# A change to a kernel

A Trainium2 kernel in Tile for eight cores. Each change is traced through the code before it is run; then its result is given, and at the end why.

## The inputs

From the reference program:

~~~python
kernel_name = 'mk_cond_resid_d2_seqx_r2_710a6b'
~~~

The reference program's inputs, by name, type and shape, before any split over the cores:

~~~text
x: bfloat16 [8, 512, 512]
cond_1024: bfloat16 [8, 512]
mask_Bx1x1xS_ff0: bfloat16 [8, 1, 1, 512]
L0_cond_c_attn_w: bfloat16 [512, 1536]
L0_cond_c_attn_b: bfloat16 [1536]
L0_cond_c_proj_w: bfloat16 [512, 512]
L0_cond_c_proj_b: bfloat16 [512]
L0_cond_uk_w: bfloat16 [512, 512]
L0_cond_uk_b: bfloat16 [512]
L0_cond_uv_w: bfloat16 [512, 512]
L0_cond_uv_b: bfloat16 [512]
L1_cond_Wx: bfloat16 [512, 512]
L1_cond_Wh: bfloat16 [512, 512]
L1_cond_b: bfloat16 [512]
~~~

## The kernel

This version passes the check below.

~~~python
import concourse.bass as bass
from concourse import mybir
from concourse.libnrt import PhysicalAddress, logical_to_physical_core_id
from concourse.masks import make_identity
from concourse.kernels.custom_comms.operand import get_peer_info
BF = mybir.dt.bfloat16
F32 = mybir.dt.float32
ACT = mybir.ActivationFunctionType
ALU = mybir.AluOpType
ENG = mybir.EngineType
RANKS = ("core_a", "core_b", "hbm")
T, D, H, HD = 512, 512, 16, 32
L = 8
C = T // L
E = 48
W = 4
GROUPS = [(0, 0, 32), (0, 32, 48), (1, 0, 32), (1, 32, 48), (0, 48, 64), (1, 48, 64)]
def input_shard_spec():
    return {
        "x": (RANKS, None, None),
        "cond_1024": (RANKS, None),
        "mask_Bx1x1xS_ff0": (RANKS, None, None, None),
    }
def to_rank0(arm):
    first = arm.logical - arm.logical % 8
    pa = PhysicalAddress.from_phys(
        logical_to_physical_core_id(first, arm.node_id_4), node_id=arm.node_id_4
    )
    return get_peer_info(arm.pa, pa)
def from_ranks(arm):
    total = 0
    for r in range(1, 8):
        pa = PhysicalAddress.from_phys(
            logical_to_physical_core_id(arm.logical + r, arm.node_id_4), node_id=arm.node_id_4
        )
        total += bin(get_peer_info(pa, arm.pa).peer_dma_mask).count("1")
    return total
class Plan:
    LAT = {"PE": 200, "ACT": 180, "DVE": 110, "POOL": 110}
    def __init__(self, rings):
        self.rings, self.tasks = rings, []
    def add(self, eng, deps, emit, take=None, free=None, at=0, bias=0):
        t = dict(eng=eng, deps=[d for d in deps if d is not None], emit=emit, take=take, free=free, at=at, bias=bias,
                 i=len(self.tasks), users=[])
        for d in t["deps"]:
            d["users"].append(t)
        self.tasks.append(t)
        return t
    def order(self):
        for t in reversed(self.tasks):
            t["tail"] = min(t["eng"].values()) + t["bias"] + max([u["tail"] + 190 for u in t["users"]], default=0)
        free = {}
        taken = {r: [] for r in self.rings}
        left, out = list(self.tasks), []
        while left:
            best = None
            for t in left:
                if any("end" not in d for d in t["deps"]):
                    continue
                ready0 = t["at"]
                if t["take"]:
                    old = taken[t["take"]]
                    n = len(old) - self.rings[t["take"]]
                    if n >= 0:
                        if "freed" not in old[n]:
                            continue
                        ready0 = max(ready0, old[n]["freed"] + 180)
                for e, dur in t["eng"].items():
                    ready = max([ready0] + [d["end"] + (self.LAT[d["on"]] if d["on"] != e else 60 if e == "DVE" else 0)
                                            for d in t["deps"]])
                    start = max(ready, free.get(e, 0))
                    key = (start + (0 if len(t["eng"]) == 1 else dur // 8), -t["tail"], t["i"])
                    if best is None or key < best[0]:
                        best = (key, t, e, start, dur)
            _, t, e, start, dur = best
            t["on"], t["start"], t["end"] = e, start, start + dur
            free[e] = t["end"]
            if t["take"]:
                taken[t["take"]].append(t)
            if t["free"] is not None:
                t["free"]["freed"] = t["end"]
            left.remove(t)
            out.append(t)
        return out
def kernel(tc, ins, outs):
    nc = tc.nc
    x, out = ins["x"], outs[0]
    scale = float(HD) ** -0.5
    with (
        tc.sbuf_pool(name="const", bufs=1) as cp,
        tc.sbuf_pool(name="work", bufs=2) as wp,
    ):
        vec = cp.tile([32, 128], BF, name="vec")
        x_sb = cp.tile([128, 4, D], BF, name="x_sb")
        wq, wk, wv, wo, wx, wh, uk, uv = (
            cp.tile([128, 4, 512], BF, name=n) for n in ("wq", "wk", "wv", "wo", "wx", "wh", "uk", "uv"))
        bv = cp.tile([128, 512], BF, name="bv")
        img = cp.tile([128, 512], BF, name="img")
        ca = ins["L0_cond_c_attn_w"].rearrange("(k p) e -> p k e", p=128)
        cab = ins["L0_cond_c_attn_b"]
        rows = lambda ap, n: ap.rearrange("(r p) -> r p", r=n)
        tiled = lambda n: ins[n].rearrange("(k p) e -> p k e", p=128)
        nc.sync.dma_start(out=x_sb[:, 0, :], in_=x[0, 0:128, :])
        nc.scalar.dma_start(out=vec[0:8, :], in_=rows(cab[0:1024], 8))
        nc.sync.dma_start(out=wq[:], in_=ca[:, :, 0:512])
        nc.scalar.dma_start(out=vec[24:28, :], in_=rows(ins["mask_Bx1x1xS_ff0"][0, 0, 0, :], 4))
        nc.sync.dma_start(out=wk[:], in_=ca[:, :, 512:1024])
        nc.scalar.dma_start(out=vec[12:16, :], in_=rows(ins["L0_cond_uk_b"], 4))
        nc.scalar.dma_start(out=vec[16:20, :], in_=rows(ins["L0_cond_uv_b"], 4))
        nc.scalar.dma_start(out=vec[28:32, :], in_=rows(ins["cond_1024"][0, :], 4))
        nc.sync.dma_start(out=x_sb[:, 1, :], in_=x[0, 128:256, :])
        nc.gpsimd.dma_start(out=vec[8:12, :], in_=rows(ins["L0_cond_c_proj_b"], 4))
        nc.gpsimd.dma_start(out=vec[20:24, :], in_=rows(ins["L1_cond_b"], 4))
        nc.sync.dma_start(out=wv[:], in_=ca[:, :, 1024:1536])
        nc.scalar.dma_start(out=img[:], in_=ins["cond_1024"][0, :].partition_broadcast(128))
        nc.sync.dma_start(out=uk[:], in_=tiled("L0_cond_uk_w"))
        nc.scalar.dma_start(out=bv[:], in_=cab[1024:1536].partition_broadcast(128))
        nc.sync.dma_start(out=uv[:], in_=tiled("L0_cond_uv_w"))
        nc.sync.dma_start(out=x_sb[:, 2:4, :], in_=x[0, 256:512, :].rearrange("(b p) d -> p b d", p=128))
        nc.sync.dma_start(out=wo[:], in_=tiled("L0_cond_c_proj_w"))
        nc.sync.dma_start(out=wx[:], in_=tiled("L1_cond_Wx"))
        nc.sync.dma_start(out=wh[:], in_=tiled("L1_cond_Wh"))
        zero = cp.tile([128, 512], BF, name="zero")
        nc.vector.memset(zero[:], 0.0)
        ident = cp.tile([128, 128], BF, name="ident")
        make_identity(nc, ident[:])
        v_aug = cp.tile([128, 4, H, HD + 1], BF, name="v_aug")
        nc.gpsimd.memset(v_aug[:, :, :, HD : HD + 1], 1.0)
        bm = cp.tile([128, 4, H], BF, name="bm")
        nc.gpsimd.memset(bm[:], 1.0)
        nc.gpsimd.affine_select(out=bm[:], in_=bm[:], pattern=[[128, 4], [-32, H]],
                                compare_op=ALU.is_ge, fill=0.0, base=0, channel_multiplier=1)
        nc.gpsimd.affine_select(out=bm[:], in_=bm[:], pattern=[[-128, 4], [32, H]],
                                compare_op=ALU.is_ge, fill=0.0, base=31, channel_multiplier=-1)
        vi = cp.tile([H, 2, 2, 4, HD + 1], BF, name="vi")
        nc.gpsimd.memset(vi[:], 0.0)
        hot = cp.tile([H, 4, 2, 2], BF, name="hot")
        nc.gpsimd.memset(hot[:], 0.0)
        nc.gpsimd.affine_select(out=hot[:], in_=hot[:], pattern=[[-4, 4], [-2, 2], [-1, 2]],
                                compare_op=ALU.not_equal, fill=1.0, base=0, channel_multiplier=1)
        st = [cp.tile([128, 4, C + 1], BF, name=f"st{i}") for i in range(W)]
        nc.gpsimd.memset(st[0][:], 0.0)
        nc.gpsimd.memset(st[1][:], 0.0)
        cols = cp.tile([128, 32], F32, name="cols")
        xT = cp.tile([128, 4, T], BF, name="xT")
        qT = cp.tile([128, 4, T], BF, name="qT")
        kT = cp.tile([128, 4, T], BF, name="kT")
        ki = cp.tile([128, 4, H], BF, name="ki")
        imgc = cp.tile([128, 8], F32, name="imgc")
        x1T = cp.tile([128, 4, 2, C, 4], BF, name="x1T")
        xwT = cp.tile([128, 4, 2, C, 4], BF, name="xwT")
        hst = cp.tile([128, 4, 2, C, 4], BF, name="hst")
        rz = cp.tile([128, 4, 2, 2, 4], F32, name="rz")
        Y = [cp.tile([4 * (c1 - c0), 8, D], BF, name=f"Y{i}") for i, (_, c0, c1) in enumerate(GROUPS)]
        BQ, BK, BP, BUK, BUV, B1, MK, IM = (slice(4 * i, 4 * i + 4) for i in range(8))
        def evac(eng, dst, src, b=None, n=128):
            if eng == "DVE":
                if b is None:
                    nc.vector.tensor_copy(out=dst, in_=src)
                else:
                    bias = cols[:, b].unsqueeze(2)
                    if len(dst.shape) == 4:
                        bias = bias.unsqueeze(3)
                    nc.vector.tensor_tensor(out=dst, in0=src, in1=bias.to_broadcast(list(dst.shape)), op=ALU.add)
            elif b is None:
                nc.scalar.activation(out=dst, in_=src, func=ACT.Copy)
            else:
                for m in range(4):
                    nc.scalar.activation(out=dst[:, m], in_=src[:, m], func=ACT.Identity,
                                         bias=cols[:, b.start + m : b.start + m + 1])
        ps_s = tc.psum_pool(name="ps_s", bufs=2)
        ps_a = tc.psum_pool(name="ps_a", bufs=2)
        ps_m = tc.psum_pool(name="ps_m", bufs=2)
        ALL = {ENG.PE, ENG.Activation, ENG.DVE, ENG.Pool}
        with tc.manual_schedule(engines=ALL), ps_m as pm:
            with ps_s as psS, ps_a as psA:
                plan = Plan({"mm": 2, "s": 2, "acc": 2, "pr": 6})
                add = plan.add
                tl = {}
                def mm_tile(key, shape, dt=F32):
                    tl[key] = pm.tile(shape, dt, name="mm", tag="mm")
                    return tl[key]
                def warm():
                    p = pm.tile([128, 512], F32, name="mm", tag="mm")
                    for _ in range(8):
                        nc.tensor.matmul(p[:], lhsT=zero[:, 0:128], rhs=zero[:], start=True, stop=True)
                def t_vectors():
                    def a(e):
                        p = mm_tile("vec", [128, 32], BF)
                        nc.tensor.transpose(p[:], vec[:], ident[0:32, 0:32])
                    def b(e):
                        nc.vector.tensor_copy(out=cols[:], in_=tl["vec"][:])
                        for i in range(W):
                            nc.vector.tensor_copy(out=st[i][:, :, 0], in_=cols[:, IM])
                    ta = add({"PE": 70}, [], a, take="mm", at=4000)
                    return add({"DVE": 340}, [ta], b, free=ta)
                X_AT = [2600, 6600, 12500, 12500]
                def t_xt(tb):
                    t = slice(tb * 128, tb * 128 + 128)
                    def a(e):
                        p = mm_tile(("xt", tb), [128, 4, 128], BF)
                        for k in range(4):
                            nc.tensor.transpose(p[:, k, :], x_sb[:, tb, k * 128 : k * 128 + 128], ident[:])
                    ta = add({"PE": 260}, [], a, take="mm", at=X_AT[tb])
                    return add({"DVE": 331, "ACT": 478}, [ta], lambda e: evac(e, xT[:, :, t], tl["xt", tb][:]), free=ta)
                def t_qk(tb, w, dst, b, at, dep):
                    t = slice(tb * 128, tb * 128 + 128)
                    def a(e):
                        p = mm_tile((b.start, tb), [128, 4, 128])
                        for m in range(4):
                            for k in range(4):
                                nc.tensor.matmul(p[:, m, :], lhsT=w[:, k, m * 128 : m * 128 + 128], rhs=xT[:, k, t],
                                                 start=(m == 0 and k == 0), stop=(k == 3), skip_group_check=True)
                    ta = add({"PE": 900}, [dep], a, take="mm", at=at)
                    return add({"DVE": 602, "ACT": 640}, [ta, vecs], lambda e: evac(e, dst[:, :, t], tl[b.start, tb][:], b), free=ta)
                def t_v(tb, dep):
                    t = slice(tb * 128, tb * 128 + 128)
                    def a(e):
                        p = mm_tile(("v", tb), [128, H, HD])
                        for k in range(4):
                            nc.tensor.matmul(p[:], lhsT=xT[:, k, t], rhs=wv[:, k, :], start=(k == 0), stop=(k == 3))
                    def b(e):
                        nc.vector.tensor_tensor(out=v_aug[:, tb, :, 0:HD], in0=tl["v", tb][:],
                                                in1=bv[:].rearrange("p (h d) -> p h d", d=HD), op=ALU.add)
                    ta = add({"PE": 900}, [dep], a, take="mm", at=9000)
                    return add({"DVE": 602}, [ta], b, free=ta)
                def t_image():
                    junk = wp.tile([128, 512], BF, name="junk")
                    last = []
                    for i, (w, b, at) in enumerate(((uk, BUK, 10500), (uv, BUV, 12000))):
                        ts = []
                        for j in range(4):
                            def a(e, w=w, i=i, j=j):
                                nc.vector.tensor_tensor_reduce(
                                    out=junk[:], in0=w[:, j, :], in1=img[:], scale=1.0, scalar=0.0,
                                    op0=ALU.mult, op1=ALU.add, accum_out=imgc[:, 4 * i + j : 4 * i + j + 1])
                            ts.append(add({"DVE": 620}, [vecs], a, at=at))
                        def c(e, i=i, b=b):
                            nc.vector.tensor_tensor(out=imgc[:, 4 * i : 4 * i + 4], in0=imgc[:, 4 * i : 4 * i + 4],
                                                    in1=cols[:, b], op=ALU.add)
                            if i == 0:
                                nc.vector.tensor_tensor(out=ki[:], in0=bm[:],
                                                        in1=imgc[:, 0:4].unsqueeze(2).to_broadcast([128, 4, H]), op=ALU.mult)
                        last.append(add({"DVE": 80 if i else 220}, ts, c))
                    dv = wp.tile([128, 4, 128], BF, name="dv")
                    def d(e):
                        for g in range(4):
                            nc.vector.tensor_scalar(out=dv[:, g, :], in0=ident[:], scalar1=imgc[:, 4 + g : 5 + g],
                                                    scalar2=None, op0=ALU.mult)
                    def m(e):
                        p = mm_tile("vi", [H, 4, 2, 2, HD])
                        for g in range(4):
                            nc.tensor.matmul(p[:, g], lhsT=bm[:, g, :], rhs=dv[:, g, :], start=(g == 0), stop=True,
                                             skip_group_check=True)
                    def f(e):
                        for a in range(2):
                            nc.vector.tensor_copy(out=vi[:, a, :, :, 0:HD], in_=tl["vi"][:, :, a].rearrange("p g r d -> p r g d"))
                            nc.vector.tensor_copy(out=vi[:, a, :, :, HD], in_=hot[:, :, a].rearrange("p g r -> p r g"))
                    td = add({"DVE": 650}, [last[1]], d)
                    tm = add({"PE": 240}, [td], m, take="mm")
                    return last[0], add({"DVE": 800}, [tm], f, free=tm)
                def t_image_scores(tb, q):
                    t = slice(tb * 128, tb * 128 + 128)
                    def a(e):
                        p = mm_tile(("psi", tb), [H, 128])
                        for g in range(4):
                            nc.tensor.matmul(p[:], lhsT=ki[:, g, :], rhs=qT[:, g, t], start=(g == 0), stop=(g == 3))
                    def b(e):
                        tl["pimg", tb] = wp.tile([H, 128], BF, name="pimg", bufs=4)
                        nc.scalar.activation(out=tl["pimg", tb][:], in_=tl["psi", tb][:], func=ACT.Exp, scale=scale)
                    ta = add({"PE": 240}, [q, imk], a, take="mm")
                    return add({"ACT": 160}, [ta], b, free=ta)
                def t_unit(tb, a, j, q, k, v, first):
                    t, kk = slice(tb * 128, tb * 128 + 128), slice(j * 128, j * 128 + 128)
                    def sc(e):
                        s = tl["s", tb, a, j] = psS.tile([128, 2, 4, 128], F32, name="s")
                        for g in range(4):
                            for r in range(2):
                                o = 32 * (2 * a + r)
                                nc.tensor.matmul(s[:, r, g, :], lhsT=kT[o : o + 32, g, kk], rhs=qT[o : o + 32, g, t],
                                                 start=True, stop=True, skip_group_check=True)
                    def ex(e):
                        pr = tl["p", tb, a, j] = wp.tile([128, 2, 4, 128], BF, name="pr", bufs=6)
                        nc.scalar.activation(out=pr[:], in_=tl["s", tb, a, j][:], func=ACT.Exp, scale=scale,
                                             bias=cols[:, MK.start + j : MK.start + j + 1])
                    def di(e):
                        pr = tl["p", tb, a, j]
                        nc.gpsimd.affine_select(out=pr[:], in_=pr[:], pattern=[[0, 8], [1, 128]],
                                                compare_op=ALU.is_ge, fill=0.0, base=0, channel_multiplier=-1)
                    def pv(e):
                        if first:
                            tl["acc", tb, a] = psA.tile([128, 512], F32, name="acc")
                        o = tl["acc", tb, a][:, 0 : 8 * (HD + 1)].rearrange("p (r g d) -> p r g d", r=2, g=4)
                        for r in range(2):
                            for g in range(4):
                                nc.tensor.matmul(o[:, r, g, :], lhsT=tl["p", tb, a, j][:, r, g, :],
                                                 rhs=v_aug[:, j, 4 * g + 2 * a + r, :],
                                                 start=(first and r == 0 and g == 0), stop=False, skip_group_check=True)
                    ts = add({"PE": 260}, [q, k], sc, take="s")
                    te = add({"ACT": 1000}, [ts], ex, take="pr", free=ts)
                    td = add({"POOL": 1040}, [te], di) if j == tb else te
                    tp = add({"PE": 215}, [td, v, prev_pv[0]], pv, take="acc" if first else None, free=te)
                    prev_pv[0] = tp
                    return tp
                def t_finish(tb, a, acc, pvs, pimg):
                    def m(e):
                        nc.tensor.matmul(tl["acc", tb, a][:, 0 : 8 * (HD + 1)], lhsT=tl["pimg", tb][:],
                                         rhs=vi[:, a].rearrange("p r g d -> p (r g d)"),
                                         start=False, stop=True, skip_group_check=True)
                    def n(e):
                        if ("ctx", tb) not in tl:
                            tl["ctx", tb] = wp.tile([128, 4, 2, 2, HD], BF, name="ctx")
                        o = tl["acc", tb, a][:, 0 : 8 * (HD + 1)].rearrange("p (r g d) -> p r g d", r=2, g=4)
                        nc.vector.reciprocal(out=rz[:, tb, a], in_=o[:, :, :, HD])
                        nc.vector.tensor_tensor(out=tl["ctx", tb][:, :, a].rearrange("p g r d -> p r g d"), in0=o[:, :, :, 0:HD],
                                                in1=rz[:, tb, a].unsqueeze(3).to_broadcast([128, 2, 4, HD]), op=ALU.mult)
                    tm = add({"PE": 135}, [pvs, pimg, imv], m)
                    return add({"DVE": 500}, [tm], n, free=acc)
                def t_flip(tb, deps):
                    def m(e):
                        p = mm_tile(("ct", tb), [128, 4, 128], BF)
                        for g in range(4):
                            nc.tensor.transpose(p[:, g, :], tl["ctx", tb][:, g].rearrange("p a r d -> p (a r d)"), ident[:])
                    def n(e):
                        tl["cT", tb] = wp.tile([128, 4, 128], BF, name="ctxT")
                        evac(e, tl["cT", tb][:], tl["ct", tb][:])
                    tm = add({"PE": 260}, deps, m, take="mm")
                    return add({"DVE": 331, "ACT": 478}, [tm], n, free=tm)
                uvc = lambda ap: ap.rearrange("p (c u v) -> p u c v", u=2, v=4)
                def t_proj(tb, dep):
                    cc = slice(tb * 16, tb * 16 + 16)
                    def m(e):
                        p = mm_tile(("pp", tb), [128, 4, 2, 64])
                        for m in range(4):
                            o = p[:, m].rearrange("p u (c v) -> p u c v", v=4)
                            for k in range(4):
                                nc.tensor.matmul(o, lhsT=wo[:, k, m * 128 : m * 128 + 128], rhs=uvc(tl["cT", tb][:, k, :]),
                                                 start=(m == 0 and k == 0), stop=False, skip_group_check=True)
                            nc.tensor.matmul(o, lhsT=x_sb[:, tb, m * 128 : m * 128 + 128], rhs=uvc(ident[:]),
                                             start=False, stop=True, skip_group_check=True)
                    tm = add({"PE": 1100}, [dep], m, take="mm", at=14500)
                    dst = x1T[:, :, :, cc, :].rearrange("p m u c v -> p m u (c v)")
                    return add({"DVE": 602, "ACT": 640}, [tm, vecs], lambda e: evac(e, dst, tl["pp", tb][:], BP), free=tm)
                def t_xw(tb, dep):
                    cc = slice(tb * 16, tb * 16 + 16)
                    def m(e):
                        p = mm_tile(("pw", tb), [128, 4, 2, 64])
                        for m in range(4):
                            for k in range(4):
                                nc.tensor.matmul(p[:, m], lhsT=wx[:, k, m * 128 : m * 128 + 128],
                                                 rhs=x1T[:, k, :, cc, :].rearrange("p u c v -> p u (c v)"),
                                                 start=(m == 0 and k == 0), stop=(k == 3), skip_group_check=True)
                    tm = add({"PE": 900}, [dep], m, take="mm", at=16500)
                    dst = xwT[:, :, :, cc, :].rearrange("p m u c v -> p m u (c v)")
                    return add({"DVE": 602, "ACT": 640}, [tm, vecs], lambda e: evac(e, dst, tl["pw", tb][:], B1), free=tm)
                def before(w, s, k, c0, c1):
                    return st[w][:, k, c0:c1] if s == 0 else hst[:, k, (s - 1) // 4, c0:c1, (s - 1) % 4]
                def after(w, s, km, c0, c1):
                    if s == L - 1 and w < W - 1:
                        return st[w + 1][:, km, c0 + 1 : c1 + 1]
                    return hst[:, km, s // 4, c0:c1, s % 4]
                def t_step0(s, dep):
                    def m(e):
                        p = mm_tile(("h", s), [128, 4, E])
                        nc.tensor.matmul(p[:], lhsT=ident[:], rhs=xwT[:, :, s // 4, 0:E, s % 4], start=True, stop=False,
                                         skip_group_check=True)
                        for k in range(4):
                            for m in range(4):
                                nc.tensor.matmul(p[:, m], lhsT=wh[:, k, m * 128 : m * 128 + 128], rhs=before(0, s, k, 0, E),
                                                 start=False, stop=(k == 3), skip_group_check=True)
                    def n(e):
                        nc.scalar.activation(out=after(0, s, slice(0, 4), 0, E), in_=tl["h", s][:], func=ACT.Tanh)
                    tm = add({"PE": 560}, [dep], m, take="mm", at=18500)
                    return add({"ACT": 220}, [tm], n, free=tm)
                for _ in range(2):
                    warm()
                vecs = t_vectors()
                prev_pv = [None]
                xts = [t_xt(tb) for tb in range(4)]
                qs = [t_qk(tb, wq, qT, BQ, 4300, xts[tb]) for tb in range(4)]
                ks = [t_qk(tb, wk, kT, BK, 5900, xts[tb]) for tb in range(4)]
                vs = [t_v(tb, xts[tb]) for tb in range(4)]
                imk, imv = t_image()
                isc = [t_image_scores(tb, qs[tb]) for tb in range(4)]
                last = None
                for tb in range(4):
                    halves = []
                    for a in range(2):
                        pvs = [t_unit(tb, a, j, qs[tb], ks[j], vs[j], j == tb) for j in [tb, *range(tb)]]
                        halves.append(t_finish(tb, a, pvs[0], pvs[-1], isc[tb]))
                    x1 = t_proj(tb, t_flip(tb, halves))
                    xw = t_xw(tb, x1)
                    if tb == E // 16 - 1:
                        last = xw
                        for s in range(L):
                            last = t_step0(s, last)
                for t in plan.order():
                    t["emit"](t["on"])
            def rows_out(g, p, part):
                u, c0, c1 = GROUPS[g]
                n = 4 * (c1 - c0)
                src = x1T if part == 0 else hst
                for k in range(4):
                    nc.tensor.matmul(p[0:n, k, :], lhsT=src[:, k, u, c0:c1, :].rearrange("p c v -> p (c v)"), rhs=ident[:],
                                     start=(part == 0 and k == 0), stop=(part == 1), skip_group_check=True)
            with tc.psum_pool(name="ps_h", bufs=2) as ph:
                for w in range(1, W):
                    c0, c1 = (E, C) if w == W - 1 else (0, C)
                    for s in range(L):
                        halves = [ph.tile([128, 2, C], F32, name=f"ph{i}") for i in range(2)]
                        def mm(m, k):
                            nc.tensor.matmul(halves[m // 2][:, m % 2, c0:c1], lhsT=wh[:, k, m * 128 : m * 128 + 128],
                                             rhs=before(w, s, k, c0, c1), start=False, stop=(k == 3), skip_group_check=True)
                        for i in range(2):
                            nc.tensor.matmul(halves[i][:, :, c0:c1], lhsT=ident[:], rhs=xwT[:, 2 * i : 2 * i + 2, s // 4, c0:c1, s % 4],
                                             start=True, stop=False, skip_group_check=True)
                        todo = []
                        if w == W - 2 and s == 4:
                            todo = [0, 1]
                        if w == W - 1 and s in (0, 4):
                            todo = [2, 3] if s == 0 else [4]
                        for g in todo:
                            p = ph.tile([128, 4, 128], F32, name="py")
                            rows_out(g, p, 0)
                            rows_out(g, p, 1)
                            n = 4 * (GROUPS[g][2] - GROUPS[g][1])
                            nc.vector.tensor_copy(out=Y[g][:, 0, :], in_=p[0:n].rearrange("p k d -> p (k d)"))
                        for m, k in ((0, 0), (0, 1), (1, 0), (1, 1), (2, 0), (2, 1)):
                            mm(m, k)
                        for m, k in ((0, 2), (0, 3), (1, 2), (1, 3)):
                            mm(m, k)
                        nc.scalar.activation(out=after(w, s, slice(0, 2), c0, c1), in_=halves[0][:, :, c0:c1], func=ACT.Tanh)
                        for m, k in ((3, 0), (3, 1), (2, 2), (2, 3), (3, 2), (3, 3)):
                            mm(m, k)
                        nc.scalar.activation(out=after(w, s, slice(2, 4), c0, c1), in_=halves[1][:, :, c0:c1], func=ACT.Tanh)
                        if w == W - 2 and s == L - 1:
                            nc.vector.tensor_copy(out=hst[:, :, 1, 0:E, 3], in_=st[W - 1][:, :, 1 : E + 1])
                p = ph.tile([128, 4, 128], F32, name="py")
                rows_out(5, p, 0)
                rows_out(5, p, 1)
                nc.vector.tensor_copy(out=Y[5][:, 0, :], in_=p[0:64].rearrange("p k d -> p (k d)"))
        rowsv = out.rearrange("b (c u v) d -> u c v b d", u=2, v=4)
        NG = len(GROUPS)
        with tc.collective(replica_groups=[list(range(8))], shared_outs=[y[:, 1:8, :] for y in Y], sems=NG) as cc:
            for arm in tc.SwitchCoreId([ENG.Pool, ENG.SP, ENG.Activation], n=256):
                if arm.logical % 8:
                    to = to_rank0(arm)
                    for i in range(NG):
                        cc.remote_dma(Y[i][:, arm.logical % 8, :], Y[i][:, 0, :], remote_sem=cc.sems[i],
                                      pid=to.peer_pid, routing_id=to.peer_routing_id, dma_engine_mask=to.peer_dma_mask)
                else:
                    cc.wait_entry_barrier(synchronizes=[])
                    for i, (u, c0, c1) in enumerate(GROUPS):
                        cc.wait_inc(cc.sems[i], from_ranks(arm), acquire=[Y[i][:, 1:8, :]])
                        for v in range(4):
                            eng = nc.scalar if i == NG - 1 and v % 2 else nc.sync
                            eng.dma_start(out=rowsv[u, c0:c1, v], in_=Y[i][:].rearrange("(c v) b d -> v c b d", v=4)[v])
~~~

## The check

Each version is built for the chip and then run in the instruction-level simulator with its race detector on. The run must end, and the outputs must be finite and agree with the reference within bounds. A version can fail by a data race, a semaphore race, a deadlock, NaN or inf, wrong values, a read of memory that it has not written, or a refusal by the build. The simulator fills memory that was never written with NaN and refuses most reads of bytes that still belong to an earlier tile. Tile gives a tile its slot at its first write; tiles of one tag take their slots in the order in which the code first writes them, while other ready work may be reordered; a deadlock over slots is found when the kernel is built.

## Change 1, to the kernel above

~~~diff
--- before.py
+++ after.py
@@ -14,7 +14,9 @@
 C = T // L
 E = 48
 W = 4
-GROUPS = [(0, 0, 32), (0, 32, 48), (1, 0, 32), (1, 32, 48), (0, 48, 64), (1, 48, 64)]
+V = 2
+U = L // V
+GROUPS = [(u, 0, E) for u in range(U)] + [(u, E, C) for u in range(U)]
 def input_shard_spec():
     return {
         "x": (RANKS, None, None),
@@ -36,7 +38,7 @@
         total += bin(get_peer_info(pa, arm.pa).peer_dma_mask).count("1")
     return total
 class Plan:
-    LAT = {"PE": 200, "ACT": 180, "DVE": 110, "POOL": 110}
+    LAT = {"PE": 210, "ACT": 190, "DVE": 130, "POOL": 130}
     def __init__(self, rings):
         self.rings, self.tasks = rings, []
     def add(self, eng, deps, emit, take=None, free=None, at=0, bias=0):
@@ -147,11 +149,11 @@
         kT = cp.tile([128, 4, T], BF, name="kT")
         ki = cp.tile([128, 4, H], BF, name="ki")
         imgc = cp.tile([128, 8], F32, name="imgc")
-        x1T = cp.tile([128, 4, 2, C, 4], BF, name="x1T")
-        xwT = cp.tile([128, 4, 2, C, 4], BF, name="xwT")
-        hst = cp.tile([128, 4, 2, C, 4], BF, name="hst")
+        x1T = cp.tile([128, 4, U, C, V], BF, name="x1T")
+        xwT = cp.tile([128, 4, U, C, V], BF, name="xwT")
+        hst = cp.tile([128, 4, U, C, V], BF, name="hst")
         rz = cp.tile([128, 4, 2, 2, 4], F32, name="rz")
-        Y = [cp.tile([4 * (c1 - c0), 8, D], BF, name=f"Y{i}") for i, (_, c0, c1) in enumerate(GROUPS)]
+        Y = [cp.tile([V * (c1 - c0), 8, D], BF, name=f"Y{i}") for i, (_, c0, c1) in enumerate(GROUPS)]
         BQ, BK, BP, BUK, BUV, B1, MK, IM = (slice(4 * i, 4 * i + 4) for i in range(8))
         def evac(eng, dst, src, b=None, n=128):
             if eng == "DVE":
@@ -211,7 +213,7 @@
                             for k in range(4):
                                 nc.tensor.matmul(p[:, m, :], lhsT=w[:, k, m * 128 : m * 128 + 128], rhs=xT[:, k, t],
                                                  start=(m == 0 and k == 0), stop=(k == 3), skip_group_check=True)
-                    ta = add({"PE": 900}, [dep], a, take="mm", at=at)
+                    ta = add({"PE": 1060}, [dep], a, take="mm", at=at)
                     return add({"DVE": 602, "ACT": 640}, [ta, vecs], lambda e: evac(e, dst[:, :, t], tl[b.start, tb][:], b), free=ta)
                 def t_v(tb, dep):
                     t = slice(tb * 128, tb * 128 + 128)
@@ -222,7 +224,7 @@
                     def b(e):
                         nc.vector.tensor_tensor(out=v_aug[:, tb, :, 0:HD], in0=tl["v", tb][:],
                                                 in1=bv[:].rearrange("p (h d) -> p h d", d=HD), op=ALU.add)
-                    ta = add({"PE": 900}, [dep], a, take="mm", at=9000)
+                    ta = add({"PE": 1060}, [dep], a, take="mm", at=9000)
                     return add({"DVE": 602}, [ta], b, free=ta)
                 def t_image():
                     junk = wp.tile([128, 512], BF, name="junk")
@@ -296,10 +298,10 @@
                                 nc.tensor.matmul(o[:, r, g, :], lhsT=tl["p", tb, a, j][:, r, g, :],
                                                  rhs=v_aug[:, j, 4 * g + 2 * a + r, :],
                                                  start=(first and r == 0 and g == 0), stop=False, skip_group_check=True)
-                    ts = add({"PE": 260}, [q, k], sc, take="s")
+                    ts = add({"PE": 300}, [q, k], sc, take="s")
                     te = add({"ACT": 1000}, [ts], ex, take="pr", free=ts)
                     td = add({"POOL": 1040}, [te], di) if j == tb else te
-                    tp = add({"PE": 215}, [td, v, prev_pv[0]], pv, take="acc" if first else None, free=te)
+                    tp = add({"PE": 300}, [td, v, prev_pv[0]], pv, take="acc" if first else None, free=te)
                     prev_pv[0] = tp
                     return tp
                 def t_finish(tb, a, acc, pvs, pimg):
@@ -326,43 +328,50 @@
                         evac(e, tl["cT", tb][:], tl["ct", tb][:])
                     tm = add({"PE": 260}, deps, m, take="mm")
                     return add({"DVE": 331, "ACT": 478}, [tm], n, free=tm)
-                uvc = lambda ap: ap.rearrange("p (c u v) -> p u c v", u=2, v=4)
+                uvc = lambda ap: ap.rearrange("p (c u v) -> p u c v", u=U, v=V)
                 def t_proj(tb, dep):
                     cc = slice(tb * 16, tb * 16 + 16)
                     def m(e):
-                        p = mm_tile(("pp", tb), [128, 4, 2, 64])
+                        p = mm_tile(("pp", tb), [128, 4, U, 16 * V])
                         for m in range(4):
-                            o = p[:, m].rearrange("p u (c v) -> p u c v", v=4)
+                            o = p[:, m].rearrange("p u (c v) -> p u c v", v=V)
                             for k in range(4):
                                 nc.tensor.matmul(o, lhsT=wo[:, k, m * 128 : m * 128 + 128], rhs=uvc(tl["cT", tb][:, k, :]),
-                                                 start=(m == 0 and k == 0), stop=False, skip_group_check=True)
-                            nc.tensor.matmul(o, lhsT=x_sb[:, tb, m * 128 : m * 128 + 128], rhs=uvc(ident[:]),
-                                             start=False, stop=True, skip_group_check=True)
-                    tm = add({"PE": 1100}, [dep], m, take="mm", at=14500)
-                    dst = x1T[:, :, :, cc, :].rearrange("p m u c v -> p m u (c v)")
-                    return add({"DVE": 602, "ACT": 640}, [tm, vecs], lambda e: evac(e, dst, tl["pp", tb][:], BP), free=tm)
+                                                 start=(m == 0 and k == 0), stop=(k == 3), skip_group_check=True)
+                    def xb(e):
+                        b = tl["xb", tb] = wp.tile([128, 4, 128], F32, name="xb", bufs=4)
+                        nc.gpsimd.tensor_tensor(out=b[:], in0=xT[:, :, tb * 128 : tb * 128 + 128],
+                                                in1=cols[:, BP].unsqueeze(2).to_broadcast([128, 4, 128]), op=ALU.add)
+                    def ev(e):
+                        for m in range(4):
+                            nc.vector.tensor_tensor(out=x1T[:, m, :, cc, :],
+                                                    in0=tl["pp", tb][:, m].rearrange("p u (c v) -> p u c v", v=V),
+                                                    in1=uvc(tl["xb", tb][:, m]), op=ALU.add)
+                    tx = add({"POOL": 1000}, [xts[tb], vecs], xb)
+                    tm = add({"PE": 1060}, [dep], m, take="mm", at=14500)
+                    return add({"DVE": 780}, [tm, tx], ev, free=tm)
                 def t_xw(tb, dep):
                     cc = slice(tb * 16, tb * 16 + 16)
                     def m(e):
-                        p = mm_tile(("pw", tb), [128, 4, 2, 64])
+                        p = mm_tile(("pw", tb), [128, 4, U, 16 * V])
                         for m in range(4):
                             for k in range(4):
                                 nc.tensor.matmul(p[:, m], lhsT=wx[:, k, m * 128 : m * 128 + 128],
                                                  rhs=x1T[:, k, :, cc, :].rearrange("p u c v -> p u (c v)"),
                                                  start=(m == 0 and k == 0), stop=(k == 3), skip_group_check=True)
-                    tm = add({"PE": 900}, [dep], m, take="mm", at=16500)
+                    tm = add({"PE": 1060}, [dep], m, take="mm", at=16500)
                     dst = xwT[:, :, :, cc, :].rearrange("p m u c v -> p m u (c v)")
                     return add({"DVE": 602, "ACT": 640}, [tm, vecs], lambda e: evac(e, dst, tl["pw", tb][:], B1), free=tm)
                 def before(w, s, k, c0, c1):
-                    return st[w][:, k, c0:c1] if s == 0 else hst[:, k, (s - 1) // 4, c0:c1, (s - 1) % 4]
+                    return st[w][:, k, c0:c1] if s == 0 else hst[:, k, (s - 1) // V, c0:c1, (s - 1) % V]
                 def after(w, s, km, c0, c1):
                     if s == L - 1 and w < W - 1:
                         return st[w + 1][:, km, c0 + 1 : c1 + 1]
-                    return hst[:, km, s // 4, c0:c1, s % 4]
+                    return hst[:, km, s // V, c0:c1, s % V]
                 def t_step0(s, dep):
                     def m(e):
                         p = mm_tile(("h", s), [128, 4, E])
-                        nc.tensor.matmul(p[:], lhsT=ident[:], rhs=xwT[:, :, s // 4, 0:E, s % 4], start=True, stop=False,
+                        nc.tensor.matmul(p[:], lhsT=ident[:], rhs=xwT[:, :, s // V, 0:E, s % V], start=True, stop=False,
                                          skip_group_check=True)
                         for k in range(4):
                             for m in range(4):
@@ -370,10 +379,9 @@
                                                  start=False, stop=(k == 3), skip_group_check=True)
                     def n(e):
                         nc.scalar.activation(out=after(0, s, slice(0, 4), 0, E), in_=tl["h", s][:], func=ACT.Tanh)
-                    tm = add({"PE": 560}, [dep], m, take="mm", at=18500)
+                    tm = add({"PE": 620}, [dep], m, take="mm", at=18500)
                     return add({"ACT": 220}, [tm], n, free=tm)
-                for _ in range(2):
-                    warm()
+                warm()
                 vecs = t_vectors()
                 prev_pv = [None]
                 xts = [t_xt(tb) for tb in range(4)]
@@ -395,15 +403,22 @@
                         for s in range(L):
                             last = t_step0(s, last)
                 for t in plan.order():
+                    print("PLAN", t["on"], t["start"], t["end"], t["emit"].__qualname__.split(".")[-3:])
                     t["emit"](t["on"])
             def rows_out(g, p, part):
                 u, c0, c1 = GROUPS[g]
-                n = 4 * (c1 - c0)
+                n = V * (c1 - c0)
                 src = x1T if part == 0 else hst
                 for k in range(4):
                     nc.tensor.matmul(p[0:n, k, :], lhsT=src[:, k, u, c0:c1, :].rearrange("p c v -> p (c v)"), rhs=ident[:],
                                      start=(part == 0 and k == 0), stop=(part == 1), skip_group_check=True)
             with tc.psum_pool(name="ps_h", bufs=2) as ph:
+                def give(g):
+                    p = ph.tile([128, 4, 128], F32, name="py")
+                    rows_out(g, p, 0)
+                    rows_out(g, p, 1)
+                    n = V * (GROUPS[g][2] - GROUPS[g][1])
+                    nc.vector.tensor_copy(out=Y[g][:, 0, :], in_=p[0:n].rearrange("p k d -> p (k d)"))
                 for w in range(1, W):
                     c0, c1 = (E, C) if w == W - 1 else (0, C)
                     for s in range(L):
@@ -412,19 +427,15 @@
                             nc.tensor.matmul(halves[m // 2][:, m % 2, c0:c1], lhsT=wh[:, k, m * 128 : m * 128 + 128],
                                              rhs=before(w, s, k, c0, c1), start=False, stop=(k == 3), skip_group_check=True)
                         for i in range(2):
-                            nc.tensor.matmul(halves[i][:, :, c0:c1], lhsT=ident[:], rhs=xwT[:, 2 * i : 2 * i + 2, s // 4, c0:c1, s % 4],
+                            nc.tensor.matmul(halves[i][:, :, c0:c1], lhsT=ident[:], rhs=xwT[:, 2 * i : 2 * i + 2, s // V, c0:c1, s % V],
                                              start=True, stop=False, skip_group_check=True)
-                        todo = []
-                        if w == W - 2 and s == 4:
-                            todo = [0, 1]
-                        if w == W - 1 and s in (0, 4):
-                            todo = [2, 3] if s == 0 else [4]
-                        for g in todo:
-                            p = ph.tile([128, 4, 128], F32, name="py")
-                            rows_out(g, p, 0)
-                            rows_out(g, p, 1)
-                            n = 4 * (GROUPS[g][2] - GROUPS[g][1])
-                            nc.vector.tensor_copy(out=Y[g][:, 0, :], in_=p[0:n].rearrange("p k d -> p (k d)"))
+                        g = None
+                        if w == W - 2 and s in (2, 4, 6):
+                            g = s // V - 1
+                        if w == W - 1 and s % V == 0:
+                            g = U - 1 + s // V
+                        if g is not None:
+                            give(g)
                         for m, k in ((0, 0), (0, 1), (1, 0), (1, 1), (2, 0), (2, 1)):
                             mm(m, k)
                         for m, k in ((0, 2), (0, 3), (1, 2), (1, 3)):
@@ -434,15 +445,12 @@
                             mm(m, k)
                         nc.scalar.activation(out=after(w, s, slice(2, 4), c0, c1), in_=halves[1][:, :, c0:c1], func=ACT.Tanh)
                         if w == W - 2 and s == L - 1:
-                            nc.vector.tensor_copy(out=hst[:, :, 1, 0:E, 3], in_=st[W - 1][:, :, 1 : E + 1])
-                p = ph.tile([128, 4, 128], F32, name="py")
-                rows_out(5, p, 0)
-                rows_out(5, p, 1)
-                nc.vector.tensor_copy(out=Y[5][:, 0, :], in_=p[0:64].rearrange("p k d -> p (k d)"))
-        rowsv = out.rearrange("b (c u v) d -> u c v b d", u=2, v=4)
+                            nc.vector.tensor_copy(out=hst[:, :, U - 1, 0:E, V - 1], in_=st[W - 1][:, :, 1 : E + 1])
+                give(2 * U - 1)
+        rowsv = out.rearrange("b (c u v) d -> u c v b d", u=U, v=V)
         NG = len(GROUPS)
         with tc.collective(replica_groups=[list(range(8))], shared_outs=[y[:, 1:8, :] for y in Y], sems=NG) as cc:
-            for arm in tc.SwitchCoreId([ENG.Pool, ENG.SP, ENG.Activation], n=256):
+            for arm in tc.SwitchCoreId([ENG.Pool, ENG.SP], n=256):
                 if arm.logical % 8:
                     to = to_rank0(arm)
                     for i in range(NG):
@@ -452,6 +460,5 @@
                     cc.wait_entry_barrier(synchronizes=[])
                     for i, (u, c0, c1) in enumerate(GROUPS):
                         cc.wait_inc(cc.sems[i], from_ranks(arm), acquire=[Y[i][:, 1:8, :]])
-                        for v in range(4):
-                            eng = nc.scalar if i == NG - 1 and v % 2 else nc.sync
-                            eng.dma_start(out=rowsv[u, c0:c1, v], in_=Y[i][:].rearrange("(c v) b d -> v c b d", v=4)[v])
+                        for v in range(V):
+                            nc.sync.dma_start(out=rowsv[u, c0:c1, v], in_=Y[i][:].rearrange("(c v) b d -> v c b d", v=V)[v])
~~~

### Trace

1. The diff, hunk by hunk.
 - `GROUPS` becomes 8 entries with U=4, V=2: four of (u,0,48), then four of (u,48,64).
 - `LAT` and several PE durations change. They feed only `Plan.order()`.
 - `x1T`, `xwT` and `hst` become [128,4,4,64,2]. `Y` becomes four tiles of 96 partitions and four of 32.
 - `t_proj` loses the `x_sb` matmul. A GpSimd task `xb` (new tag "xb", F32, bufs=4) and a DVE task `ev` replace that matmul and the biased `evac`.
 - `t_xw`, `before`, `after` and `t_step0` index by V.
 - One `warm()` is dropped and a `print` added.
 - `give(g)` replaces the inline row output, on a new timetable.
 - The collective gets 8 semaphores, `ENG.Activation` leaves the switch, and every output DMA goes to `nc.sync`.

2. Shapes. A token is c*8 + u*V + v, with U*V = 8 = L. `x1T` has 4*4*64*2 = 2048 elements per partition, the same as 4*2*64*4. `Y` grows from six tiles of 8 KiB per partition to eight, so +16 KiB. `xb` adds 4 × 2 KiB.

 Is there room? Weights, x_sb and xT/qT/kT take about 48 KiB, x1T/xwT/hst 12 KiB, v_aug 4.1 KiB, small const tiles about 7 KiB and Y 64 KiB. The work pool takes about 29 KiB: pr 12, xb 8, and junk, dv, ctx and ctxT 8 together, plus pimg 1. That is about 165 KiB, against about 208 usable by the Trainium skill's SBUF page. It fits.

3. `t_proj` on PE. `p` is [128,4,4,32] F32 = 2048 bytes, one bank. `o = p[:, m].rearrange("p u (c v) -> p u c v", v=V)` is [128,4,16,2], and `uvc(tl["cT", tb][:, k, :])` is 16*4*2 = 128 columns in the same shape.

 Could the removed matmul have carried needed state? `start=(m == 0 and k == 0)` clears the bank's bits once. For m=1..3 the k=0 matmul finds clear bits and overwrites, then k=1..3 add. `stop` now falls on k==3, the last write. The accumulation is complete.

4. Does the residual survive? Formerly x_sb through ident plus bias `BP`. Now `xb = xT[:, :, tb*128...] + cols[:, BP]`. `xT[p,k,t]` is feature k*128+p of token t, and the bias column m belongs to feature m*128+p, so `xb[:, m]` matches `pp[:, m]`. `ev` adds `uvc(tl["xb", tb][:, m])`, [128,4,16,2], to the PSUM view and writes `x1T[:, m, :, cc, :]`, also [128,4,16,2]. For tb=2, token 256+8*c'+2u+v lands at c=32+c', within cc=32:48. The values agree, and `xb` is even F32.

5. Operand legality. `xb` runs on GpSimd: `xT` and `cols` are SBUF and so is the output, so the ban on PSUM for GpSimd is not touched. Mixed BF and F32 inputs go through the ordinary fp32 elementwise path. In `ev` only `in0` is PSUM, so the limit of one PSUM tensor input for VectorE holds. Its patterns have at most three free dims, as have those of `t_finish`'s multiply.

6. Who writes `xT` and `cols` before `xb`? `tx = add({"POOL": 1000}, [xts[tb], vecs], xb)` names both writers, and `ev` depends on `[tm, tx]`, so `tl["xb", tb]` exists when `ev` is emitted. Four bufs serve four tb values, so no slot is reused. With `ev` as `free=tm`, the mm bank is released after its last reader.

7. Can the reordered plan jam a ring? `order()` holds a taker until `"freed" in old[n]`, so mm, s, acc and pr are covered. The pr ring (6) could starve if later units took all six while an earlier pv lacked its own. Blocks 2 and 3 wait for 12500. At a shared PE start the larger tail wins, and k2 feeds the earlier part of the pv chain, so k2 should precede q3. Then only a unit or two can overtake the diagonal.

 The untracked `ctx` and `ctxT` rings of two are not jammed by block 2 if flip 0 and proj 0 are emitted before its finish. The ACT load of 2+4+6 exps at 1000 each puts block 2's finish well past 14500. The exact order cannot be formed on paper, so a small doubt stays.

8. `t_step0` depends only on xw of tb=2, yet reads chunks 0..47. xw of tb=0 and 1 is ready several µs earlier, with the same `at=16500`. The four POOL tasks could delay an `ev`, but tx0 and tx1 become ready near 5–7 µs and tx2 near 13–14 µs, before their projections. The order stands on that estimate.

9. Recurrence indices. s=1 reads `hst[...,0,...,0]`, which s=0 wrote. s=4 reads (3//2, 3%2) = (1,1), written by `after(w,3)`. s=7 with w<3 writes `st[w+1]` columns 1:65 of 65 (1:49 for w=0). In w=3, s=7 writes `hst[...,3,48:64,1]`. The copy after w=2 fills `hst[:, :, U - 1, 0:E, V - 1]` = (3,1), the one slot that s=7 skipped. Right.

10. `give` timetable. w=2, s=2 gives g=0: rows u=0 are steps 0 and 1, already emitted in this sweep. s=4 gives g=1 and s=6 gives g=2. w=3, s=0 gives g=3: u=3, chunks 0:48, after the copy. s=2, 4, 6 give g=4, 5, 6 with chunks 48:64 of steps 0-1, 2-3, 4-5. `give(2 * U - 1)` gives g=7 after step 7. All eight appear once.

 Does a later step overwrite a group before it is read? Sweep 3 writes only 48:64, and the first four groups read only 0:48. That closes it.

11. `rows_out` at n=96: lhsT is [128,96], output `p[0:96, k, :]`. Is 96 columns legal and properly cleared? The Trainium skill's PSUM page says the clear covers the quadrants written, here three, starting at partition 0. Part 0 with k=0 clears them, k=1..3 overwrite, and part 1 adds. n=32 covers one quadrant exactly. `py`, `ph0` and `ph1` at two each use 6 banks, and mm 2, for 8 in all.

12. Output. `Y[i]` as "(c v) b d -> v c b d" with v=2 gives [48,8,512] or [16,8,512], partition step 2 in dim 0 only. `rowsv[u, c0:c1, v]` has the same shape. Chunks 0:48 and 48:64 over four u and two v cover all 512 tokens.

13. Collective. `sems=NG` and `shared_outs` both have 8 entries, and sender and receiver both loop over `i` below 8. Each wait still expects `from_ranks(arm)`, one increment per mask bit per sender. The output DMAs' outermost counts of 48 and 16 both divide by 16, so full sprays remain possible.

 With Activation out of the switch, does an arm still use it? The only `nc.scalar` line is gone. The engine behind `cc.remote_dma` is not printed.

14. `print` reads `t["start"]` and `__qualname__`, present on functions and lambdas alike. One `warm()` fewer merely takes a slot less often, and nothing reads its tile.

15. Weighing. No certain fault was met. The riskiest new access is `ev` reading `xb` in the permuted `uvc` order. It is closed by `[tm, tx]` and by matching [128,4,16,2] shapes. What remains is the unformed plan order and the unseen engine of `remote_dma`. The forecast is a pass.

Verdict before the run: it passes the check (chance of passing: 82 in 100).

### Result

The version read memory that it had not written, or went out of bounds.

~~~text
concourse.bass_interp.WorkerFailure: Worker process crashed during simulation: 1 (exit code 1), 2 (exit code 1), 3 (exit code 1), 4 (exit code 1), 5 (exit code 1), 6 (exit code 1), 7 (exit code 1), 8 (exit code 1)
Worker 1 raised RuntimeError: Attempt to read data for sbuf tensor xwT_165 (id: 35) accessed memory that's partially uninitialized
(The other workers' errors are in this exception's `raised`, and on stderr.)
~~~

## Trying a fix

The message says that a worker read xwT where part of the range was never written. Tensor id 35 and name xwT_165 identify it; no line is named. The later sweeps are emitted after the whole plan, so the likely reader is t_step0. Its identity matmul reads xwT[:, :, s // V, 0:E, s % V], which is chunks 0:48 from blocks 0, 1 and 2. Its only dependency is xw of block 2. Step 8 of the trace saw this gap and trusted times. xw of blocks 0 and 1 has no users, hence a tail near 1850, against about 9800 for the steps. The changed durations and the DVE-only ev in t_proj likely let order() emit a step first. A repair must name all three writers; at t_step0 this also raises the tails of blocks 0 and 1.

~~~diff
--- before.py
+++ after.py
@@ -380,5 +380,5 @@
                     def n(e):
                         nc.scalar.activation(out=after(0, s, slice(0, 4), 0, E), in_=tl["h", s][:], func=ACT.Tanh)
-                    tm = add({"PE": 620}, [dep], m, take="mm", at=18500)
+                    tm = add({"PE": 620}, [dep, *xws], m, take="mm", at=18500)
                     return add({"ACT": 220}, [tm], n, free=tm)
                 warm()
@@ -391,5 +391,5 @@
                 imk, imv = t_image()
                 isc = [t_image_scores(tb, qs[tb]) for tb in range(4)]
-                last = None
+                last, xws = None, []
                 for tb in range(4):
                     halves = []
@@ -398,7 +398,7 @@
                         halves.append(t_finish(tb, a, pvs[0], pvs[-1], isc[tb]))
                     x1 = t_proj(tb, t_flip(tb, halves))
-                    xw = t_xw(tb, x1)
+                    xws.append(t_xw(tb, x1))
                     if tb == E // 16 - 1:
-                        last = xw
+                        last = xws[-1]
                         for s in range(L):
                             last = t_step0(s, last)
~~~

When the steps are built, xws holds the tasks of blocks 0, 1 and 2, so order() cannot emit a step before all chunks 0:48 are written. No tile, bank or semaphore is added. The plan order shifts, which could upset the untracked ctx and ctxT rings of two, but the larger tails pull flips and projections of early blocks forward. A fault hidden in the collective, where the engine of remote_dma is unseen, remains possible. Chance of passing: 85 in 100.

The patched version passed the check.

The pass confirms that `xws` supplies the missing order; it does not show which block was late or which cost moved it, and the patched version was not run on a chip. It cures the fault and gives up no needed overlap: for s>0 the extra edges repeat what the chain implies. "about 9800" should be 9570 (8 × 1030 + 7 × 190). The `ctx` and `ctxT` rings of two still lack a `take`.

## Why change 1 failed

Under `manual_schedule` the order in which `plan.order()` emits tasks is the program order, and only `deps` tie a reader to its writer; the rings only hold back takers. The single dependency also stood in the passing kernel, where only the modelled times protected it. A chip running the failing order would also be harmed: the read precedes the write in the program, so those chunks would hold leftover bytes and enter the recurrence. This follows from the code; not run.

The trace in hindsight. Step 8 went wrong. It saw that `t_step0` "depends only on xw of tb=2, yet reads chunks 0..47", then closed the question with "xw of tb=0 and 1 is ready several µs earlier". That was an estimate of a greedy plan, made without working the plan out, and the change altered the very costs on which it rested.

A ready time does not fix an emission time, because `order()` breaks equal starts by tail. The chain of tb=2 up to step 0, with the eight recurrence steps in its tail, outranks the `t_xw` tasks of tb=0 and tb=1 wherever starts tie.

Step 7 admitted that the order could not be formed on paper, which should have left step 8 open. Step 15 then named `ev` as the riskiest access and omitted this one. Steps 4 and 5 hold: the patched version keeps that arithmetic and those operands, and it passed.

To carry over. When a change alters costs or engines in a cost-driven emission order, check that every reader of a buffer filled piecewise has a dependency, direct or through other tasks, on each piece's writer; an estimated time is no edge.
